# A change to a kernel

A Trainium2 kernel in raw Bass. Each change is traced through the code before it is run; then its result is given, and at the end why.

## The inputs

From the reference program:

~~~python
kernel_name = 'mk_conv_preact_d4_conv_nchw16_29c659'
~~~

The reference program's inputs, by name, type and shape:

~~~text
x: float32 [1, 16, 2048, 2048]
L0_conv_weights: float32 [15, 16, 16]
L0_conv_bias: float32 [15]
L1_conv_weights: float32 [15, 16, 16]
L1_conv_bias: float32 [15]
L2_conv_weights: float32 [15, 16, 16]
L2_conv_bias: float32 [15]
L3_conv_weights: float32 [15, 16, 16]
L3_conv_bias: float32 [15]
~~~

## The kernel

This version passes the check below. Parts that the changes do not touch are left out, as marked.

~~~python
import itertools
from contextlib import ExitStack
import numpy as np
import concourse.bass as bass
from concourse import mybir
LAYERS = 4
CH = 16
BLK = 128
PAIR = 2 * CH
SUB = 4
RANGE = 64
WROWS = 2
WIDE = PAIR * WROWS
COLS = BLK // WIDE
CHUNKS = RANGE // WROWS
# ... lines 16 to 74 stand in the diff
    for q in range(1, groups // 2):
        out.append([(0, q, SUB * q, n - SUB * q), (n - SUB * q, groups - q, n - SUB * q, SUB * q)])
    return out + [[(0, groups // 2, n // 2, n // 2)]]
def lay_out(x):
# ... lines 79 to 109 stand in the diff
    return np.ascontiguousarray(twos).reshape(count // 2, BLK, 2 * n), np.ascontiguousarray(z[count - 1, :, 0:n // 2])
def put_back(twos_out, half_out, diag_out, n):
    count = len(strips(n))
    o = np.zeros((count, BLK, n), np.float32)
    o[:count - 1] = twos_out.reshape(count // 2, BLK, 2, n).transpose(0, 2, 1, 3).reshape(count - 1, BLK, n)
    o[count - 1, :, 0:n // 2] = half_out
    o = o.reshape(count, SUB, 2, CH, n)
# ... lines 117 to 119 left out
        for at, g, j, width in strip:
# ... lines 121 to 129 left out
    for row, rho, s, d, on_u, on_v in ((U, R_RHO, S_RHO, D_RHO, SAME, SWAP), (V, R_GAM, S_GAM, D_GAM, SWAP, SAME)):
# ... lines 131 to 152 left out
    for row, rho, s in ((U, R_RHO, S_RHO), (V, R_GAM, S_GAM), (E, R_DIA, S_DIA)):
# ... lines 154 to 164 left out
    for row, by in ((E, 1 / n), (B, -1 / n)):
# ... lines 166 to 170 left out
def constants(n):
    eye = np.eye
    part = np.arange(BLK)
    sub_of, half, chan_of = part // PAIR, part // CH % 2, part % CH
    v_half, v_chan = part % WIDE // (CH * WROWS), part // WROWS % CH
    v_sub = part % WROWS * COLS + part // WIDE
    sign = np.where(half == 0, 1., -1.)
# ... lines 178 to 183 left out
    blocks = ((f[:, None] // CH == f // CH) & (f >= 3 * CH)) | ((f[:, None] < 3 * CH) & (f < 3 * CH))
# ... lines 185 to 193 left out
    one = np.ones(BLK)
    pieces = {
        "ident": eye(BLK),
        "terms": np.repeat(np.array([by for part in matrix_terms(n) for _, _, by in part]).T, CH, axis=0),
        "sub": (sub_of[:, None] == np.arange(SUB)).astype(np.float64),
        "v_sub": (v_sub[:, None] == np.arange(SUB)).astype(np.float64),
        "v_own": (part[:, None] % WROWS == np.arange(WROWS)).astype(np.float64),
        "pair": ((v_half * CH + v_chan)[:, None] == np.arange(PAIR)) / n,
# ... lines 202 to 208 stand in the diff
        "feat_scale": np.where(f < 3 * CH, 1., .5)[:, None],
        "energy": same_group * energy[r // CH],
        "energy_mean": same_group * centre[r // CH],
        "centre": eye(ROWS) - same_group * centre[r // CH] * (o < 4 * CH),
# ... lines 213 to 220 left out
    where, at = {}, 0
    blob = np.zeros((BLK, sum(v.shape[1] for v in pieces.values())), np.float32)
    for name, v in pieces.items():
        blob[:v.shape[0], at:at + v.shape[1]] = v
        where[name] = (v.shape[0], at, v.shape[1])
        at += v.shape[1]
    return blob, where
def build(nc, n, v, twos, half, dia, weights, biases, const_f32, twos_out, half_out, out_dia, where):
# ... lines 229 to 240 stand in the diff
    units.insert(HALF_AT, (half_strip,))
    order = [(u, k, q) for u, unit in enumerate(units) for k, q in enumerate(unit)]
    BANK = min(512, n)
    banks = n // BANK
    quarter = n // 4
    ctx = ExitStack()
    with ctx:
        def sb(name, shape, dt=F32):
            return ctx.enter_context(nc.sbuf_tensor(name, shape, dt))
# ... lines 250 to 265 stand in the diff
            d = units[u][0] // 2
            return two_buf[d % TWOS], d % TWOS, d // TWOS
        def stores_of(d):
            return 3 if d == 0 else 2 if d < BY_STRIP else 1
        def stored(d, turn):
            return 16 * (turn if d >= BY_STRIP else turn - 1 + stores_of(d))
# ... lines 272 to 274 left out
        col_sum = sb("col_sum", [BLK, nb, PAIR])
        row_sum = sb("row_sum", [BLK, groups])
        row_term = row_sum
        stage_buf = sb("stage", [BLK, max(2 * REGIONS * (WIDE + MARKS), n)])
        stage = stage_buf[:, 0:2 * REGIONS * (WIDE + MARKS)].rearrange("p (s m w) -> p s m w", s=2, m=REGIONS)
        col_term = stage_buf[:, 0:n]
        shared = sb("shared", [BLK, REGIONS * WIDE + nb * FEATS])
        gram_all = shared[:, 0:REGIONS * WIDE].rearrange("p (m w) -> p m w", m=REGIONS)
# ... lines 283 to 285 left out
        gram = sb("gram", [BLK, WIDE])
        gram_own = sb("gram_own", [BLK, PAIR])
        dia_in = sb("dia_in", [BLK, nb, CH])
# ... lines 289 to 303 left out
        col = sb("col", [ROWS, 8])
        mixer = sb("mixer", [BLK, SUB, PAIR])
        coef = sb("coef", [FEATS, 5, CH])
        coef_t = sb("coef_t", [FEATS, SUB, PAIR])
        krow = sb("krow", [1, CH])
        k_all = rs[0:1, :, :].rearrange("p r f -> p (r f)")[:, 0:BLK]
# ... lines 310 to 320 stand in the diff
        ps = ctx.enter_context(nc.psum_tensor("ps", [BLK, 8, 512], F32))
# ... lines 322 to 348 stand in the diff
        rs_done, ones_done = sem("rs_done"), sem("ones_done")
# ... lines 350 to 355 stand in the diff
        terms_ready, col_term_done, row_term_done = sem("terms_ready"), sem("col_term_done"), sem("row_term_done")
        mixed, finished = sem("mixed"), sem("finished")
        half_mixed, half_finished = sem("half_mixed"), sem("half_finished")
        dia_ready, dia_taken, dia_out = sem("dia_ready"), sem("dia_taken"), sem("dia_out")
        block = ctx.enter_context(nc.Block())
        @block.sync
# ... lines 362 to 374 stand in the diff
            sp.wait_ge(dia_cov_done, 1)
# ... lines 376 to 384 stand in the diff
            for d in range(TWOS, half_strip // 2):
                sp.wait_ge(z_out[d % TWOS], stored(d % TWOS, d // TWOS))
                load(d)
            for s in range(TWOS):
                sp.wait_ge(z_out[s], stored(s, len(range(s, half_strip // 2, TWOS))))
            sp.wait_ge(z_out[TWOS], 16)
            sp.wait_ge(dia_out, 16 * 4)
        @block.gpsimd
        def _(pool):
            own = [0]
            def link(ins):
                own[0] += 1
# ... lines 397 to 429 stand in the diff
                by = c("terms")
                pool.wait_ge(weights_in, 16)
                pool.wait_ge(const_in, 16)
                pool.wait_ge(mean_cleared, 1)
                link(nc.gpsimd.memset(step_m[0:ROWS], 0.0))
                yield
                for i, (o, k, _) in enumerate(step_terms):
# ... lines 437 to 444 stand in the diff
                    j = len(step_terms) + i
# ... lines 446 to 470 stand in the diff
            while left:
                dst = gram_all[:, 0:left, 0:WIDE] if left > 1 else gram[:, :].unsqueeze(1)
                link(nc.gpsimd.tensor_tensor(dst, gram_all[:, 0:left, 0:WIDE], gram_all[:, left:2 * left, 0:WIDE], ALU.add))
                left //= 2
            g3 = gram[:, :].rearrange("p (c a) -> p c a", a=WROWS)
            link(nc.gpsimd.tensor_tensor(g3, g3, c("v_own").unsqueeze(1).to_broadcast([BLK, PAIR, WROWS]), ALU.mult))
            link(nc.gpsimd.tensor_tensor(gram_own[:, :], g3[:, :, 0], g3[:, :, 1], ALU.add))
            nc.gpsimd.tensor_tensor(rs[:, 0, 3 * CH:4 * CH], gram_own[:, 0:CH], gram_own[:, CH:], ALU.add)
            nc.gpsimd.tensor_tensor(rs[:, 1, 4 * CH:], gram_own[:, 0:CH], gram_own[:, CH:], ALU.subtract).then_inc(rs_done, 1)
            pool.wait_ge(to_pe, 1)
            nc.gpsimd.memset(ones, 1.0).then_inc(ones_done, 1)
        @block.scalar
        def _(act):
# ... lines 484 to 500 stand in the diff
                    act.wait_ge(const_in, 16)
                    act.wait_ge(matrices_in, 1)
# ... lines 503 to 509 stand in the diff
                act.wait_ge(from_pe, 4 * layer + 5)
                nc.scalar.activation(col[:, 4:5], ps[0:ROWS, 2, 0:1], ACT.Sqrt, bias=c("eps")).then_inc(root_out, 1)
            root(0)
            act.wait_ge(f2_ready, 1)
            for b in range(banks):
                last = nc.scalar.activation(f2[:, b * BANK:(b + 1) * BANK], ps[0:FEATS, 4 + b, 0:BANK], ACT.Copy,
                                            scale=c("feat_scale"))
            last.then_inc(f2_done, 1)
            for layer in range(1, LAYERS):
                root(layer)
            for b in range(banks):
                act.wait_ge(terms_ready, 2 + b)
                nc.scalar.activation(col_term[:, b * BANK:(b + 1) * BANK], ps[:, 4 + b, 0:BANK],
                                     ACT.Copy).then_inc(col_term_done, 1)
            for p, (u, k, q) in enumerate(order):
                buf, s, _ = home(u)
# ... lines 526 to 533 left out
                elif k == len(units[u]) - 1:
                    act.wait_ge(finished, p + 1)
                    act.dma_start(half_out if s == TWOS else twos_out[units[u][0] // 2], buf).then_inc(z_out[s], 16)
# ... lines 537 to 541 left out
        def _(dve):
            own = [0]
            def link(ins):
                own[0] += 1
# ... lines 546 to 572 stand in the diff
                    nc.vector.tensor_copy(step_mean[96:97, :, 0:4 * CH],
                                          beta[96:97].unsqueeze(2).to_broadcast([1, LAYERS, 4 * CH]))
                    link(nc.vector.memset(rs[:, :, :], 0.0))
                    link(nc.vector.memset(normed[:, :], 0.0))
# ... lines 577 to 583 stand in the diff
            dve.wait_ge(sum_added, len(tiles))
            dve.wait_ge(from_pe, 1)
            by_row = ps[:, 0, 0:nb * PAIR].rearrange("p (b c) -> p b c", c=PAIR)
            nc.vector.scalar_tensor_tensor(f1[:, :, 0:CH], col_sum[:, :, CH:], 1.0 / n, by_row[:, :, 0:CH],
                                           ALU.mult, ALU.add)
            link(nc.vector.scalar_tensor_tensor(f1[:, :, CH:2 * CH], col_sum[:, :, 0:CH], 1.0 / n, by_row[:, :, CH:],
                                                ALU.mult, ALU.add))
            nc.vector.tensor_reduce(feat_sum[:, 0:2 * CH], f1[:, :, 0:2 * CH].rearrange("p b c -> p c b"), AX.X,
                                    ALU.add).then_inc(to_pe, 1)
            dve.wait_ge(to_pe, 1)
            dve.wait_ge(from_pe, 2)
# ... lines 595 to 598 left out
            tt(f1[:, :, 4 * CH:], f1[:, :, 0:CH], f1[:, :, CH:2 * CH], ALU.subtract).then_inc(to_pe, 1)
# ... lines 600 to 603 left out
            nc.vector.tensor_scalar(m80[:, 1, 3 * CH:4 * CH], mean[0:1, 0:CH], 2.0 * n, None,
                                    ALU.mult).then_inc(to_pe, 1)
            dve.wait_ge(from_pe, 3)
# ... lines 607 to 609 left out
            tt(phi[:, :], phi[:, :], dia_cov[:, :], ALU.add).then_inc(to_pe, 1)
            for layer in range(LAYERS):
                done = 4 * layer + 3
                dve.wait_ge(from_pe, done + 1)
                nc.vector.tensor_copy(col[:, 0:1], ps[0:ROWS, 0, 0:1]).then_inc(dve_own, 1)
                tt(prod[:, :], state[:, 0:FEATS], ps[0:ROWS, 1, 0:FEATS], ALU.mult).then_inc(dve_own, 1)
# ... lines 616 to 619 left out
                nc.vector.tensor_reduce(col[:, 2:3], prod[:, :], AX.X, ALU.add).then_inc(to_pe, 1)
                dve.wait_ge(from_pe, done + 2)
# ... lines 622 to 627 left out
                tt(normed[0:ROWS, FEATS + layer:FEATS + layer + 1], col[:, 0:1], col[:, 6:7], ALU.mult).then_inc(to_pe, 1)
                dve.wait_ge(from_pe, done + 3)
                tt(state_t[:, :], state_t[:, :], ps[0:FEATS, 0, 256:256 + ROWS], ALU.add).then_inc(to_pe, 1)
                dve.wait_ge(from_pe, done + 4)
                if layer < LAYERS - 1:
                    tt(state[:, :], state[:, :], ps[0:ROWS, 3, 0:FEATS + 1], ALU.add).then_inc(to_pe, 1)
                else:
                    own[0] += 1
                    tt(mean_row[:, :], mean_row[:, :], ps[0:1, 6, 0:ROWS], ALU.add).then_inc(dve_own, 1)
# ... lines 637 to 643 left out
            nc.vector.tensor_copy(coef_t[:, :, :], coef[:, 0:2].rearrange("f h c -> f (h c)").unsqueeze(1).to_broadcast(
                [FEATS, SUB, PAIR])).then_inc(to_pe, 1)
            dve.wait_ge(from_pe, pe_out + 1)
            link(tt(krow[:, :], mean_row[:, U_], ps[0:1, 2, 0:CH], ALU.subtract))
            nc.vector.tensor_copy(k_all.rearrange("z (r c) -> z r c", c=CH),
                                  krow[:, :].unsqueeze(1).to_broadcast([1, BLK // CH, CH])).then_inc(to_pe, 1)
            tt(mixer[:, :, :], ps[:, 0, 0:PAIR].unsqueeze(1).to_broadcast([BLK, SUB, PAIR]),
               sub.unsqueeze(2).to_broadcast([BLK, SUB, PAIR]), ALU.mult).then_inc(to_pe, 1)
            dve.wait_ge(terms_ready, 1)
            link(nc.vector.tensor_copy(k_col[:, :], ps[:, 2, 64:65]))
            nc.vector.tensor_scalar(row_term[:, :], ps[:, 3, 0:groups], k_col[:, :], None, ALU.add).then_inc(row_term_done, 1)
            dve.wait_ge(row_term_done, 1)
            dve.wait_ge(col_term_done, banks // 2)
            for p, (u, k, q) in enumerate(order):
                buf, first = strip_buf(u, k), 4 * (p % 2)
                acc = ps[:, first:first + banks, 0:BANK]
                if p == 0:
                    dve.wait_ge(half_mixed, 1)
                    nc.vector.scalar_tensor_tensor(
                        buf[:, 0:n // 2].rearrange("p (b w) -> p b w", w=BANK), acc[:, 0:banks // 2], row_term[:, 0:1],
                        col_term[:, 0:n // 2].rearrange("p (b w) -> p b w", w=BANK), ALU.add,
                        ALU.add).then_inc(half_finished, 1)
                    dve.wait_ge(col_term_done, banks)
                dve.wait_ge(mixed, p + 1)
                for at, g, j, width in todo[q] if p else [(n // 2, 0, n // 2, n // 2)]:
                    done = 0
                    while done < width:
                        b, off = divmod(at + done, BANK)
                        rest = width - done
                        if off == 0 and rest >= BANK:
                            wide = rest // BANK
                            ins = nc.vector.scalar_tensor_tensor(
# ... lines 676 to 680 left out
                        else:
                            piece = min(BANK - off, rest)
                            ins = nc.vector.scalar_tensor_tensor(
# ... lines 684 to 687 left out
                if q == half_strip:
                    dve.wait_ge(dia_ready, 1)
                    for m in range(4):
                        last = nc.vector.tensor_copy(dia_sb[32 * m:32 * m + CH, :],
                                                     ps[32 * m:32 * m + CH, first + 3, 0:quarter])
                    last.then_inc(dia_taken, 1)
# ... lines 694 to 747 stand in the diff
            spin(14)
            pe.wait_ge(to_pe, 2)
            cov = ps[0:FEATS, 3, 0:FEATS]
            for b in range(nb):
                mm(cov, f1[:, b], f1[:, b], start=b == 0, stop=False)
# ... lines 753 to 758 left out
            mm(cov, c("gram_q"), rs[:, 1], start=False, stop=True).then_inc(from_pe, 1)
            spin(6)
            for layer in range(LAYERS):
# ... lines 762 to 765 left out
                mm(ps[0:ROWS, 0, 0:1], c("centre"), state[:, FEATS:], start=True, stop=True).then_inc(from_pe, 1)
                if layer == 0:
                    pe.wait_ge(gram_staged, len(spans))
# ... lines 769 to 776 left out
                mm(ps[0:ROWS, 2, 0:1], c("energy_mean"), col[:, 1:2], start=False, stop=True).then_inc(from_pe, 1)
                if layer:
                    spin(7, 7)
                else:
                    for b in range(nb):
                        last = nc.tensor.transpose(ps[0:FEATS, 4 + b * BLK // BANK, b * BLK % BANK:b * BLK % BANK + BLK],
                                                   f1[:, b], ident)
                    last.then_inc(f2_ready, 1)
                pe.wait_ge(to_pe, ready + 2)
                mean_col = normed[:, FEATS + layer:FEATS + layer + 1]
                mm(ps[0:FEATS, 0, 256:256 + ROWS], normed[0:ROWS, 0:FEATS], step_m[0:ROWS, layer],
                   start=True, stop=True).then_inc(from_pe, 1)
                if layer < LAYERS - 1:
                    mm(ps[0:ROWS, 3, 0:FEATS], step_m[0:ROWS, layer], normed[0:ROWS, 0:FEATS], start=True, stop=True)
                    mm(ps[0:ROWS, 3, FEATS:FEATS + 1], step_mean[:, layer], mean_col, start=True,
                       stop=True).then_inc(from_pe, 1)
                else:
                    mm(ps[0:1, 6, 0:ROWS], mean_col, step_mean[:, layer], start=False, stop=True).then_inc(from_pe, 1)
# ... lines 795 to 801 left out
            mm(ps[:, 0, CH:PAIR], c("spread_nq"), state_t[:, Q_], start=False, stop=True).then_inc(from_pe, 1)
# ... lines 803 to 808 left out
            mm(ps[:, 2, 64:65], k_all, one, start=True, stop=True).then_inc(terms_ready, 1)
# ... lines 810 to 815 left out
            for p, (u, k, q) in enumerate(order):
                buf, first = strip_buf(u, k), 4 * (p % 2)
                _, s, turn = home(u)
# ... lines 819 to 825 left out
                pe.wait_ge(z_in[s], 16 * (turn + 1))
                for at in range(0, width, BANK):
                    piece = min(BANK, width - at)
                    last = mm(ps[:, first + at // BANK, 0:piece], mixer[:, :, :].rearrange("p a m -> p (a m)"),
                              buf[:, at:at + piece], start=True, stop=True)
                    if p == 0 and at + BANK == n // 2:
                        last.then_inc(half_mixed, 1)
# ... lines 833 to 835 left out
                last.then_inc(mixed, 1)
                if q == half_strip:
                    pe.wait_ge(ones_done, 1)
                    for m in range(4):
                        dst = ps[32 * m:32 * m + CH, first + 3, 0:quarter]
                        mm(dst, state_t[:, E_], f2[:, m * quarter:(m + 1) * quarter], start=True, stop=False)
                        last = mm(dst, mean_row[:, E_], ones[:, 0:quarter], start=False, stop=True)
                    last.then_inc(dia_ready, 1)
# ... lines 844 to 850 stand in the diff
        aps[name] = nc.dram_tensor(name, a.shape, mybir.dt.from_np(a.dtype), kind="ExternalInput").ap()
        return aps[name]
    x = np.asarray(x)
    n = x.shape[2]
    nb = n // BLK
    blob, where = constants(n)
# ... lines 857 to 860 left out
    half = dram("half_in", half_in)
# ... lines 862 to 873 left out
~~~

## The check

Each version is built for the chip and then run in the instruction-level simulator with its race detector on. The run must end, and the outputs must be finite and agree with the reference within bounds. A version can fail by a data race, a semaphore race, a deadlock, NaN or inf, wrong values, a read of memory that it has not written, or a refusal by the build. The simulator fills memory that was never written with NaN and refuses most reads of bytes that still belong to an earlier tile.

## Change 1, to the kernel above

~~~diff
--- before.py
+++ after.py
@@ -16,59 +16,55 @@
 REGIONS = CHUNKS // COLS
 BANK_REGIONS = 4
 MARKS = 2
-DATA = PAIR * SUB
-EIGHT = 2 * DATA + MARKS * COLS
-VW = RANGE // SUB // 2 * EIGHT
+SPAN = 2 * RANGE
+PAIR_DATA = PAIR * SPAN
+PAIR_SLOT = PAIR_DATA + SPAN
+HALF = RANGE // 2
 QUAD = 4
-DIA_TURN = 3
+DIA_TURN = 4
 PLACE_FROM = 8
 HALF_AT = 16
 BY_STRIP = 2
-V_SLOTS = 2 * QUAD
+PAIR_SLOTS = QUAD
 ROWS = 6 * CH
 FEATS = 5 * CH
 EPS = 1e-5
 U_, V_, E_, B_, P_, Q_ = (slice(CH * k, CH * k + CH) for k in range(6))
 (D_DIA, D_GAM, D_TRACE, D_RHO, D_TOTAL, R_DIA, SWAP, R_GAM, SAME, S_DIA, S_GAM, ALL_TRACE, R_RHO, S_RHO,
  ALL_TOTAL) = range(15)
-def quads(n):
+def groups_of_tiles(n):
     nb = n // BLK
-    plain = {2 * J + e: [[(0, BLK, 2 * J + e, (J + k) % nb, False)] for k in range(1, nb // 2 + (J < nb // 2))]
-             for J in range(nb) for e in range(2)}
-    high, low = list(range(nb // 2)), list(range(nb // 2, nb))
-    mixed = nb // 4
-    couples = list(zip(high[:mixed], low[:mixed]))
-    for side in (high[mixed:], low[mixed:]):
-        couples += list(zip(side[0::2], side[1::2]))
-    split, pure, odd = [], {}, []
-    for J, K in couples:
-        ranges = (2 * J, 2 * J + 1, 2 * K, 2 * K + 1)
-        count = [len(plain[r]) for r in ranges]
-        def left(xyz):
-            x, y, z = xyz
-            return (count[0] - x - y, count[1] - 3 + x, count[2] - z, count[3] - 6 + z + y)
-        xyz = next(p for p in itertools.product(range(QUAD), repeat=3)
-                   if min(left(p)) >= 0 and sum(k % QUAD > 0 for k in left(p)) == 1)
-        x, y, z = xyz
-        tri = [[(0, 64, 2 * b, b, True), (64, BLK, 2 * b + 1, b, True)] for b in (J, K)]
-        rect = [(64, BLK, 2 * J, J, False), (0, 64, 2 * K + 1, K, False)]
-        for special, (r, use), (s, other) in ((tri[0], (2 * J, x), (2 * J + 1, 3 - x)),
-                                              (rect, (2 * J, y), (2 * K + 1, 3 - y)),
-                                              (tri[1], (2 * K, z), (2 * K + 1, 3 - z))):
-            split.append([special] + [plain[r].pop() for _ in range(use)] + [plain[s].pop() for _ in range(other)])
-        for r in ranges:
-            while len(plain[r]) >= QUAD:
-                pure.setdefault(r // 2, []).append([plain[r].pop() for _ in range(QUAD)])
-            if plain[r]:
-                odd.append(plain[r])
-    odd.sort(key=len)
-    split += [odd[k] + odd[-1 - k] for k in range(len(odd) // 2)]
-    last = max(pure, key=lambda b: len(pure[b]))
-    return split + [g for b in pure if b != last for g in pure[b]] + pure[last], last, len(pure[last])
-def pair_tiles(n):
-    return [tile for group in quads(n)[0] for tile in group]
-def quad_ranges(n):
-    return [list(dict.fromkeys(piece[2] for tile in group for piece in tile)) for group in quads(n)[0]]
+    parts = BLK // HALF
+    def plain_tile(p, g, k):
+        return [(0, BLK, h, (2 * p + h) * BLK + HALF * g, (2 * p + h + k) % nb, 0) for h in range(2)]
+    def diagonal(up, low, at):
+        return [piece for h in range(2)
+                for piece in ((at, BLK, h, (2 * up + h) * BLK + at, 2 * up + h, 1),
+                              (0, at, h, (2 * low + h) * BLK + at - HALF, 2 * low + h, -1)) if piece[0] < piece[1]]
+    plain = {parts * p + g: [plain_tile(p, g, k) for k in range(1, nb // 2 + (2 * p < nb // 2))]
+             for p in range(nb // 2) for g in range(parts)}
+    couples = [(nb // 4 + i, i) for i in range(nb // 4)]
+    out = [([diagonal(up, low, BLK) for up, low in two], [parts * low + parts - 1 for _, low in two])
+           for two in (couples[:2], couples[2:])]
+    for up, low in couples:
+        plain[parts * up].append(diagonal(up, low, 0))
+    mixed = {g: [([diagonal(up, low, HALF * g)] + [plain[parts * up + g].pop() for _ in range(QUAD - 1)],
+                  [parts * up + g, parts * low + g - 1]) for up, low in couples] for g in range(1, parts)}
+    late = parts * couples[-1][0] + parts - 2
+    pure = [([plain[r].pop() for _ in range(QUAD)], [r, r])
+            for r in [r for r in plain if r < late or r > late + 1] + [late, late + 1] for _ in range(len(plain[r]) // QUAD)]
+    for one, two in zip(mixed[1], mixed[2]):
+        out += [one, two]
+    for k, one in enumerate(mixed[3]):
+        out += [one, pure[k]]
+    return out + pure[len(mixed[3]):], late
+def column_cuts(tile, nb):
+    cuts = []
+    for lo, hi, half, _, J, _ in tile:
+        if half == 0:
+            for a, b in [(lo, 2 * lo), (2 * lo, hi)] if hi - lo > lo > 0 else [(lo, hi)]:
+                cuts += [(a, b, 0, 2, J)] if J + 1 < nb else [(a, b, 0, 1, J), (a, b, 1, 2, 0)]
+    return cuts
 def strips(n):
     groups = n // SUB
     out = [[(0, 0, 0, n)]]
@@ -79,31 +75,23 @@
     n = x.shape[2]
     x = x[0]
     xt = np.ascontiguousarray(x.transpose(0, 2, 1))
-    tiles = pair_tiles(n)
-    v = np.zeros((len(tiles), BLK, RANGE // SUB // 2, EIGHT), np.float32)
-    row = np.arange(RANGE)[:, None]
-    first_of = (0, DATA + MARKS * COLS)
-    ranges = quad_ranges(n)
+    tiles = [tile for tiles, _ in groups_of_tiles(n)[0] for tile in tiles]
+    v = np.zeros((len(tiles) // 2, BLK, PAIR, 2, 2, HALF), np.float32)
     for t, tile in enumerate(tiles):
-        for lo, hi, r, J, half in tile:
-            at = DATA + COLS * ranges[t // QUAD].index(r)
-            v[t, lo:hi, :, at:at + COLS] = 1.0
-            i, j = row + r * RANGE, J * BLK + np.arange(lo, hi)[None]
+        for lo, hi, half, first, J, side in tile:
+            i, j = first + np.arange(HALF)[:, None], J * BLK + np.arange(lo, hi)[None]
             for h, a in enumerate((x, xt)):
-                blk = a[:, r * RANGE:(r + 1) * RANGE, J * BLK + lo:J * BLK + hi]
-                if half:
-                    blk = np.where((i <= j if h == 0 else i < j)[None], blk, np.float32(0))
-                blk = blk.reshape(CH, RANGE // SUB // 2, 2, SUB, hi - lo).transpose(4, 1, 2, 0, 3)
-                for e in range(2):
-                    at = first_of[e] + h * CH * SUB
-                    v[t, lo:hi, :, at:at + CH * SUB] = blk[:, :, e].reshape(hi - lo, RANGE // SUB // 2, CH * SUB)
+                blk = a[:, first:first + HALF, J * BLK + lo:J * BLK + hi]
+                if side:
+                    kept = side * (j - i) >= (0 if h == 0 else 1)
+                    blk = np.where(kept[None], blk, np.float32(0))
+                v[t // 2, lo:hi, h * CH:(h + 1) * CH, half, t % 2] = blk.transpose(2, 0, 1)
     z = np.zeros((len(strips(n)), SUB, 2, CH, n), np.float32)
     for q, strip in enumerate(strips(n)):
         for at, g, j, width in strip:
             for h, a in enumerate((x, xt)):
                 z[q, :, h, :, at:at + width] = a[:, SUB * g:SUB * g + SUB, j:j + width].transpose(1, 0, 2)
-    v = v.reshape(len(tiles) // 2, 2, BLK, VW).transpose(0, 2, 1, 3)
-    return np.ascontiguousarray(v).reshape(len(tiles) // 2, BLK, 2 * VW), *as_units(z.reshape(len(strips(n)), BLK, n))
+    return v.reshape(len(tiles) // 2, BLK, PAIR_DATA), *as_units(z.reshape(len(strips(n)), BLK, n))
 def as_units(z):
     count, _, n = z.shape
     twos = z[:count - 1].reshape(count // 2, 2, BLK, n).transpose(0, 2, 1, 3)
@@ -202,7 +190,6 @@
         "mean": np.full((BLK, BLK), 1. / n),
         "gram_p": gram_place(3 * CH, one),
         "gram_q": gram_place(4 * CH, v_sign),
-        "dia_scale": np.broadcast_to(np.where(f < 4 * CH, 1., -1.) / (2. * n * n), (BLK, FEATS)),
         "blocks": blocks,
         "eps": np.full((ROWS, 1), EPS),
         "block_scale": blocks * np.where(f < 3 * CH, 1. / n, -.5 / n),
@@ -229,12 +216,12 @@
     F32 = mybir.dt.float32
     ALU, ACT, AX = mybir.AluOpType, mybir.ActivationFunctionType, mybir.AxisListType
     nb = n // BLK
-    sums = n // 2 // PAIR
+    sums = n // 2 // (2 * PAIR)
     groups = n // SUB
     per_block = BLK // SUB
-    tiles = pair_tiles(n)
-    spans = quad_ranges(n)
-    _, late_block, late_quads = quads(n)
+    spans, late_range = groups_of_tiles(n)
+    tiles = [tile for group, _ in spans for tile in group]
+    late_quads = 2
     todo = strips(n)
     half_strip = len(todo) - 1
     units = [(2 * d, 2 * d + 1) for d in range(half_strip // 2)]
@@ -250,16 +237,18 @@
         def sem(name):
             return ctx.enter_context(nc.semaphore(name))
         Z_OWN = 15
-        early = sb("early", [BLK, V_SLOTS * VW])
+        early = sb("early", [BLK, PAIR_SLOTS * PAIR_SLOT])
         ring_own = sb("ring_own", [BLK, Z_OWN, n])
-        vbuf = early[:, :].rearrange("p (s w) -> p s w", s=V_SLOTS)
+        marks = early[:, :].rearrange("p (s w) -> p s w", s=PAIR_SLOTS)[:, :, PAIR_DATA:].rearrange(
+            "p s (m e r) -> p s m e r", e=2, m=MARKS)
         own_twos = (Z_OWN - 1) // 2
-        spread = ring_own[:, 2 * own_twos - 1, :].rearrange("p (g a) -> p g a", a=SUB)
-        after = min(V_SLOTS * VW // n, 8) // 2
+        spread = ring_own[:, 2 * own_twos - 1, :].rearrange("p (h g l) -> p h g l", h=WROWS, l=COLS)
+        after = PAIR_SLOTS
         TWOS = own_twos + after
         half_buf = ring_own[:, Z_OWN - 1, 0:n // 2]
         two_buf = [ring_own[:, 2 * s:2 * s + 2, :].rearrange("p s w -> p (s w)") for s in range(own_twos)]
-        two_buf += [early[:, 2 * (after - 1 - k) * n:2 * (after - k) * n] for k in range(after)]
+        last_pairs = range(len(tiles) // 2 - after, len(tiles) // 2)
+        two_buf += [early[:, d % PAIR_SLOTS * PAIR_SLOT:d % PAIR_SLOTS * PAIR_SLOT + 2 * n] for d in last_pairs]
         def home(u):
             if units[u] == (half_strip,):
                 return half_buf, TWOS, 0
@@ -310,11 +299,12 @@
         k_col = sb("k_col", [BLK, 1])
         ones = col_sum[0:1, :, :].rearrange("p b c -> p (b c)")
         early_size = LAYERS * 16 * CH + 2 * nb * FEATS
-        early_slots = -(-(early_size + n // 2 + sums * PAIR) // n)
+        early_slots = -(-(early_size + n // 2 + sums * 2 * PAIR) // n)
         early_use = ring_own[:, Z_OWN - early_slots:, :].rearrange("p s w -> p (s w)")
-        part_sum = ring_own[:, Z_OWN - 1, n // 2:n // 2 + sums * PAIR].rearrange("p (s c) -> p s c", c=PAIR)
+        part_sum = ring_own[:, Z_OWN - 1, n // 2:n // 2 + sums * 2 * PAIR].rearrange("p (s h c) -> p s h c", h=2, c=PAIR)
         at = LAYERS * 15 * CH
         wt = early_use[0:ROWS, 0:at].rearrange("p (k l o) -> p k l o", l=LAYERS, k=15)
+        dia_both = early_use[:, at:at + 2 * nb * FEATS]
         dia2 = early_use[:, at:at + nb * FEATS].rearrange("p (b f) -> p b f", f=FEATS)
         dia2s = early_use[:, at + nb * FEATS:at + 2 * nb * FEATS].rearrange("p (b f) -> p b f", f=FEATS)
         part_w = early_use[0:ROWS, at + 2 * nb * FEATS:at + 2 * nb * FEATS + LAYERS * CH].rearrange("p (l o) -> p l o", l=LAYERS)
@@ -322,27 +312,23 @@
         def regions(q):
             half = ps[:, q % 2 * 4:q % 2 * 4 + 4, 0:BANK_REGIONS * (WIDE + MARKS)]
             return half.rearrange("p b (m w) -> p b m w", m=BANK_REGIONS)
-        late = slice(late_block * per_block, (late_block + 1) * per_block)
+        late = slice(late_range * REGIONS, (late_range + 2) * REGIONS)
         dia_acc = ps[0:FEATS, 0, 512 - FEATS:512]
         def c(name):
             rows, at, width = where[name]
             return const[0:rows, at:at + width]
         ident, sub = c("ident"), c("sub")
-        def chunk(s, k, marked):
-            eight, odd = divmod(k // COLS, 2)
-            at = DATA if odd and marked else DATA + MARKS * COLS if odd else 0
-            wide = WIDE + MARKS if marked else WIDE
-            first = s * VW + eight * EIGHT + at
-            return early[:, first:first + wide * COLS].rearrange("p (e b) -> p e b", b=COLS)[:, :, k % COLS]
-        def pairs_of(s):
-            got = vbuf[:, s]
-            return bass.AP(got.tensor, got.offset, [list(got.ap[0]), [SUB, PAIR], [EIGHT, RANGE // SUB // 2],
-                                                    [DATA + MARKS * COLS, 2], [1, SUB]])
-        v_in = [sem(f"v_in{s}") for s in range(V_SLOTS // 2)]
+        def chunk(s, e, k, marked):
+            got = early[:, s * PAIR_SLOT:(s + 1) * PAIR_SLOT].rearrange("p (i r) -> p i r", r=RANGE)
+            return got[:, 0:WIDE + MARKS if marked else WIDE, e * HALF + k]
+        def rows_of(s, e):
+            got = early[:, s * PAIR_SLOT:s * PAIR_SLOT + PAIR_DATA]
+            return got.rearrange("p (c h e r) -> p c h e r", h=WROWS, e=2, r=HALF)[:, :, :, e]
+        v_in = [sem(f"v_in{s}") for s in range(PAIR_SLOTS)]
         z_in = [sem(f"z_in{s}") for s in range(TWOS + 1)]
         z_out = [sem(f"z_out{s}") for s in range(TWOS + 1)]
         const_in, dia_loaded, weights_in = sem("const_in"), sem("dia_loaded"), sem("weights_in")
-        dia_scaled, dia_multiplied, dia_cov_done = sem("dia_scaled"), sem("dia_multiplied"), sem("dia_cov_done")
+        dia_multiplied, dia_cov_done = sem("dia_multiplied"), sem("dia_cov_done")
         gram_done, summed, sum_added = sem("gram_done"), sem("summed"), sem("sum_added")
         gram_staged, gram_added, rows_added = sem("gram_staged"), sem("gram_added"), sem("rows_added")
         spread_early, spread_late = sem("spread_early"), sem("spread_late")
@@ -350,6 +336,7 @@
         matrices_in, biases_in = sem("matrices_in"), sem("biases_in")
         mean_cleared = sem("mean_cleared")
         dia_cleared, dia_built = sem("dia_cleared"), sem("dia_built")
+        marks_set, marks_ready = sem("marks_set"), sem("marks_ready")
         pool_own, dve_own = sem("pool_own"), sem("dve_own")
         to_pe, from_pe = sem("to_pe"), sem("from_pe")
         f2_ready, f2_done, root_out = sem("f2_ready"), sem("f2_done"), sem("root_out")
@@ -362,13 +349,13 @@
         def _(sp):
             def load(d):
                 sp.dma_start(two_buf[d % TWOS], twos[d]).then_inc(z_in[d % TWOS], 16)
-            for t in range(0, len(tiles), 2):
-                s = t % V_SLOTS
-                if t >= V_SLOTS:
-                    sp.wait_ge(gram_done, t - V_SLOTS + 2)
-                    sp.wait_ge(summed, t - V_SLOTS + 2)
-                sp.dma_start(early[:, s * VW:(s + 2) * VW], v[t // 2]).then_inc(v_in[s // 2], 16)
-                if t == V_SLOTS - 2:
+            for d in range(len(tiles) // 2):
+                s = d % PAIR_SLOTS
+                if d >= PAIR_SLOTS:
+                    sp.wait_ge(gram_done, 2 * (d - PAIR_SLOTS + 1))
+                    sp.wait_ge(summed, 2 * (d - PAIR_SLOTS + 1))
+                sp.dma_start(early[:, s * PAIR_SLOT:s * PAIR_SLOT + PAIR_DATA], v[d]).then_inc(v_in[s], 16)
+                if d == PAIR_SLOTS - 1:
                     sp.dma_start(const[:, :], const_f32).then_inc(const_in, 16)
                     sp.dma_start(dia_in[:, :, :], dia).then_inc(dia_loaded, 16)
             sp.wait_ge(matrices_in, 1)
@@ -376,9 +363,9 @@
             for d in range(own_twos - 1):
                 load(d)
             sp.dma_start(half_buf, half).then_inc(z_in[TWOS], 16)
-            sp.wait_ge(gram_done, len(tiles))
-            sp.wait_ge(summed, len(tiles))
-            for d in range(own_twos, TWOS):
+            for d, pair in zip(range(own_twos, TWOS), last_pairs):
+                sp.wait_ge(gram_done, 2 * (pair + 1))
+                sp.wait_ge(summed, 2 * (pair + 1))
                 load(d)
             sp.wait_ge(from_pe, 1)
             load(own_twos - 1)
@@ -397,33 +384,34 @@
                 ins.then_inc(pool_own, 1)
                 pool.wait_ge(pool_own, own[0])
             def add_quad(q):
-                got = stage[:, q % 2].rearrange("p (m e) w -> p m e w", e=2)
-                total = gram_all[:, :, 0:WIDE].rearrange("p (m e) w -> p m e w", e=2)
+                got = stage[:, q % 2]
                 pool.wait_ge(gram_staged, q + 1)
                 if q:
                     pool.wait_ge(rows_added, q)
-                for k, r in enumerate(spans[q]):
-                    rows = row_sum[:, r * REGIONS:(r + 1) * REGIONS].rearrange("p (m e) -> p m e", e=2)
-                    for e in range(2):
-                        last = nc.gpsimd.tensor_tensor(rows[:, :, e], rows[:, :, e],
-                                                       got[:, :, e, k if e else WIDE + k], ALU.add)
+                for mark, r in enumerate(spans[q][1]):
+                    rows = row_sum[:, r * REGIONS:(r + 1) * REGIONS]
+                    last = nc.gpsimd.tensor_tensor(rows, rows, got[:, :, WIDE + mark], ALU.add)
+                    if mark < MARKS - 1:
+                        link(last)
                 last.then_inc(rows_added, 1)
                 if q == len(spans) - 1:
                     pool.wait_ge(rows_added, len(spans))
                     pool.wait_ge(matrices_in, 1)
-                    nc.gpsimd.tensor_tensor(spread[:, late], row_sum[:, late].unsqueeze(2).to_broadcast([BLK, per_block, SUB]),
-                                            c("v_sub").unsqueeze(1).to_broadcast([BLK, per_block, SUB]),
-                                            ALU.mult).then_inc(spread_late, 1)
+                    for h in range(WROWS):
+                        last = nc.gpsimd.tensor_tensor(
+                            spread[:, h, late], row_sum[:, late].unsqueeze(2).to_broadcast([BLK, 2 * REGIONS, COLS]),
+                            c("v_sub")[:, COLS * h:COLS * h + COLS].unsqueeze(1).to_broadcast([BLK, 2 * REGIONS, COLS]), ALU.mult)
+                    last.then_inc(spread_late, 1)
                 if q:
                     pool.wait_ge(gram_added, q)
-                for e in range(2):
-                    at = MARKS if e else 0
-                    last = nc.gpsimd.tensor_tensor(total[:, :, e], total[:, :, e], got[:, :, e, at:at + WIDE], ALU.add)
+                for m in (0, REGIONS // 2):
+                    total = gram_all[:, m:m + REGIONS // 2]
+                    last = nc.gpsimd.tensor_tensor(total, total, got[:, m:m + REGIONS // 2, 0:WIDE], ALU.add)
                 last.then_inc(gram_added, 1)
             link(nc.gpsimd.memset(gram_all[:, :, :], 0.0))
             link(nc.gpsimd.memset(col_sum[:, :, :], 0.0))
             link(nc.gpsimd.memset(row_sum[:, :], 0.0))
-            nc.gpsimd.memset(dia2[:, :, :], 0.0).then_inc(dia_cleared, 1)
+            nc.gpsimd.memset(dia_both, 0.0).then_inc(dia_cleared, 1)
             pool.wait_ge(dia_cleared, 1)
             def matrices():
                 step_terms, more_terms = matrix_terms(n)
@@ -437,8 +425,7 @@
                     dst = step_m[0:ROWS, :, o * CH:(o + 1) * CH]
                     link(nc.gpsimd.tensor_scalar(part_w, wt[:, k], by[:, i:i + 1], None, ALU.mult))
                     link(nc.gpsimd.tensor_tensor(dst, dst, part_w, ALU.add))
-                    if i % 2:
-                        yield
+                    yield
                 link(nc.gpsimd.tensor_copy(step_mean[0:ROWS], step_m[0:ROWS]))
                 yield
                 for i, (o, k, _) in enumerate(more_terms):
@@ -446,25 +433,41 @@
                     dst = step_mean[0:ROWS, :, o * CH:(o + 1) * CH]
                     link(nc.gpsimd.tensor_scalar(part_w, wt[:, k], by[:, j:j + 1], None, ALU.mult))
                     link(nc.gpsimd.tensor_tensor(dst, dst, part_w, ALU.add))
-                    if i % 2:
-                        yield
+                    yield
                 nc.gpsimd.drain().then_inc(matrices_in, 1)
             between = matrices()
             for t, tile in enumerate(tiles):
                 pool.wait_ge(summed, t + 1)
                 if t:
                     pool.wait_ge(sum_added, t)
-                blocks = list(dict.fromkeys(piece[3] for piece in tile))
-                for J in blocks:
-                    lo = min(piece[0] for piece in tile if piece[3] == J)
-                    hi = max(piece[1] for piece in tile if piece[3] == J)
-                    last = nc.gpsimd.tensor_tensor(col_sum[lo:hi, J], col_sum[lo:hi, J], part_sum[lo:hi, t % sums], ALU.add)
+                cuts = column_cuts(tile, nb)
+                for lo, hi, h, end, J in cuts:
+                    to = col_sum[lo:hi, J:J + end - h]
+                    last = nc.gpsimd.tensor_tensor(to, to, part_sum[lo:hi, t % sums, h:end], ALU.add)
+                    if (lo, hi, h, end, J) != cuts[-1]:
+                        link(last)
                 last.then_inc(sum_added, 1)
+                if t == 3:
+                    pool.wait_ge(sum_added, 4)
+                    pool.wait_ge(gram_done, 4)
+                    link(nc.gpsimd.memset(marks[:, 0:2, 0], 1.0))
+                    link(nc.gpsimd.memset(marks[:, 0:2, 1], 0.0))
+                    link(nc.gpsimd.memset(marks[0:2 * HALF, 0, 0, 0], 0.0))
+                    link(nc.gpsimd.memset(marks[0:2 * HALF, 0, 1, 0], 1.0))
+                    nc.gpsimd.drain().then_inc(marks_ready, 1)
+                if t == 8 * DIA_TURN - 2:
+                    pool.wait_ge(sum_added, t + 1)
+                    pool.wait_ge(gram_done, 8 * DIA_TURN - 3)
+                    link(nc.gpsimd.memset(marks[0:3 * HALF, 2, 0, 0], 0.0))
+                    link(nc.gpsimd.memset(marks[0:3 * HALF, 2, 1, 0], 1.0))
+                    nc.gpsimd.drain().then_inc(marks_ready, 1)
                 if t >= PLACE_FROM:
                     pool.wait_ge(sum_added, t + 1)
                     next(between, None)
+                if t == QUAD + 1:
+                    add_quad(0)
                 if t % QUAD == 1 and t > QUAD:
-                    add_quad(t // QUAD - 1)
+                    add_quad(t // QUAD)
             add_quad(len(spans) - 1)
             pool.wait_ge(gram_added, len(spans))
             left = REGIONS // 2
@@ -484,17 +487,19 @@
             act.dma_start(wt[:, :, :, :].rearrange("p k l o -> p (k l o)"), weights).then_inc(weights_in, 16)
             act.dma_start(bias_sb[96:97, :, :].rearrange("p l k -> p (l k)"), biases).then_inc(biases_in, 16)
             for q in range(len(spans)):
-                act.wait_ge(gram_done, QUAD * (q + 1))
+                act.wait_ge(gram_done, QUAD * q if q else 2)
                 if q >= 2:
                     act.wait_ge(gram_added, q - 1)
                 nc.scalar.activation(stage[:, q % 2].rearrange("p (b m) w -> p b m w", m=BANK_REGIONS),
                                      regions(q), ACT.Copy).then_inc(gram_staged, 1)
-                if q == 1:
+                if q == QUAD:
                     act.wait_ge(dia_loaded, 16)
                     act.wait_ge(dia_cleared, 1)
-                    for first in (3 * CH, 4 * CH):
+                    for first, sign in ((3 * CH, 1), (4 * CH, -1)):
                         nc.scalar.activation(dia2[:, :, first:first + CH], dia_in[:, :, :], ACT.Copy).then_inc(dia_built, 1)
-                if q == DIA_TURN * 2 - 1:
+                        nc.scalar.activation(dia2s[:, :, first:first + CH], dia_in[:, :, :], ACT.Copy,
+                                             scale=sign / (2. * n * n)).then_inc(dia_built, 1)
+                if q == DIA_TURN * 2 + 1:
                     act.wait_ge(dia_multiplied, 1)
                     nc.scalar.activation(dia_cov[:, :], dia_acc, ACT.Copy).then_inc(dia_cov_done, 1)
                 if q == len(spans) - 2:
@@ -503,7 +508,7 @@
                     act.wait_ge(rows_added, len(spans) - late_quads)
                     for a in range(SUB):
                         for first, end in [p for p in ((0, late.start), (late.stop, groups)) if p[0] < p[1]]:
-                            last = nc.scalar.activation(spread[:, first:end, a], row_sum[:, first:end], ACT.Copy,
+                            last = nc.scalar.activation(spread[:, a // COLS, first:end, a % COLS], row_sum[:, first:end], ACT.Copy,
                                                         scale=c("v_sub")[:, a:a + 1])
                     last.then_inc(spread_early, 1)
             def root(layer):
@@ -546,27 +551,30 @@
                 ins.then_inc(dve_own, 1)
                 dve.wait_ge(dve_own, own[0])
             tt = nc.vector.tensor_tensor
+            link(nc.vector.memset(marks, 0.0))
+            for s in range(2):
+                nc.vector.memset(marks[:, s, 0, 0], 1.0)
+                nc.vector.memset(marks[:, s, 1, 1], 1.0)
+            link(nc.vector.memset(marks[:, 2:4, 0], 1.0))
+            nc.vector.memset(marks[0:HALF, 2, 0, 0], 0.0)
+            nc.vector.memset(marks[0:HALF, 2, 1, 0], 1.0).then_inc(marks_set, 1)
             for t in range(len(tiles)):
-                s = t % V_SLOTS
-                dve.wait_ge(v_in[s // 2], 16 * (t // V_SLOTS + 1))
+                s, e = t // 2 % PAIR_SLOTS, t % 2
+                dve.wait_ge(v_in[s], 16 * (t // 2 // PAIR_SLOTS + 1))
                 if t >= sums:
                     dve.wait_ge(sum_added, t - sums + 1)
-                nc.vector.tensor_reduce(
-                    part_sum[:, t % sums],
-                    pairs_of(s), AX.XYZ, ALU.add).then_inc(summed, 1)
-                if t == 12:
+                nc.vector.tensor_reduce(part_sum[:, t % sums].rearrange("p h c -> p c h"), rows_of(s, e), AX.X,
+                                        ALU.add).then_inc(summed, 1)
+                if t == 20:
                     dve.wait_ge(const_in, 16)
                     dve.wait_ge(dia_loaded, 16)
-                    dve.wait_ge(dia_built, 2)
-                    tt(dia2s[:, :, :], dia2[:, :, :], c("dia_scale").unsqueeze(1).to_broadcast([BLK, nb, FEATS]),
-                       ALU.mult).then_inc(dia_scaled, 1)
                     nc.vector.tensor_copy(f1[:, :, 2 * CH:3 * CH], dia_in[:, :, :])
                     nc.vector.tensor_reduce(feat_sum[:, 2 * CH:], dia_in[:, :, :].rearrange("p b c -> p c b"), AX.X, ALU.add)
                     nc.vector.tensor_copy(state[:, 0:FEATS], c("state"))
                     link(nc.vector.tensor_copy(state_t[:, :], c("state_t")))
                 if t == 1:
                     nc.vector.memset(step_mean[96:97], 0.0).then_inc(mean_cleared, 1)
-                if t == 16:
+                if t == 32:
                     dve.wait_ge(biases_in, 16)
                     dve.wait_ge(mean_cleared, 1)
                     link(nc.vector.tensor_reduce(beta[96:97], bias_sb[96:97], AX.X, ALU.add))
@@ -577,7 +585,7 @@
                     nc.vector.memset(normed[96:97, FEATS:], 1.0)
                     nc.vector.memset(m80[:, :, :], 0.0)
                     link(nc.vector.memset(mean_row[:, :], 0.0))
-                if t == 8 * DIA_TURN:
+                if t == 48:
                     dve.wait_ge(dia_cov_done, 1)
                     link(tt(dia_cov[:, :], dia_cov[:, :], c("blocks"), ALU.mult))
             dve.wait_ge(matrices_in, 1)
@@ -694,54 +702,63 @@
         @block.tensor
         def _(pe):
             mm = nc.tensor.matmul
-            def quad(parity, turn):
-                for slot in range(QUAD * parity, QUAD * parity + QUAD):
-                    opens, closes = slot % QUAD == 0, slot % QUAD == QUAD - 1
-                    if slot % 2 == 0:
-                        pe.wait_ge(v_in[slot // 2], 16 * (turn + 1))
-                    for k in range(CHUNKS):
-                        m, lane = k // COLS, k % COLS * WIDE
-                        last = mm(regions(parity)[lane:lane + WIDE, m // BANK_REGIONS, m % BANK_REGIONS],
-                                  chunk(slot, k, False), chunk(slot, k, True),
-                                  start=opens and m % BANK_REGIONS == 0,
-                                  stop=closes and m % BANK_REGIONS == BANK_REGIONS - 1)
-                    last.then_inc(gram_done, 1)
-            quad(0, 0)
-            quad(1, 0)
+            def tile(parity, s, e, opens, closes):
+                for k in range(CHUNKS):
+                    m, lane = k // COLS, k % COLS * WIDE
+                    last = mm(regions(parity)[lane:lane + WIDE, m // BANK_REGIONS, m % BANK_REGIONS],
+                              chunk(s, e, k, False), chunk(s, e, k, True),
+                              start=opens and m % BANK_REGIONS == 0,
+                              stop=closes and m % BANK_REGIONS == BANK_REGIONS - 1)
+                last.then_inc(gram_done, 1)
+            def two_pairs(parity, loads):
+                for k, s in enumerate((0, 1) if parity else (2, 3)):
+                    pe.wait_ge(v_in[s], 16 * loads)
+                    for e in range(2):
+                        tile(parity, s, e, k == e == 0, k == e == 1)
             def turns(first, end):
                 with pe.Fori(first, end) as turn:
-                    pe.wait_ge(gram_staged, 2 * turn - 1)
-                    quad(0, turn)
-                    pe.wait_ge(gram_staged, 2 * turn)
-                    quad(1, turn)
-            turns(1, DIA_TURN)
-            pe.wait_ge(gram_staged, 2 * DIA_TURN - 1)
-            pe.wait_ge(dia_scaled, 1)
+                    pe.wait_ge(gram_staged, 2 * turn + 1)
+                    two_pairs(0, turn + 1)
+                    pe.wait_ge(marks_ready, 1)
+                    pe.wait_ge(gram_staged, 2 * turn + 2)
+                    two_pairs(1, turn + 2)
+            pe.wait_ge(marks_set, 1)
+            for s in range(2):
+                pe.wait_ge(v_in[s], 16)
+                for e in range(2):
+                    tile(s, s, e, e == 0, e == 1)
+            turns(0, DIA_TURN)
+            pe.wait_ge(marks_ready, 2)
+            pe.wait_ge(gram_staged, 2 * DIA_TURN + 1)
+            pe.wait_ge(dia_built, 4)
             for b in range(nb):
                 last = mm(dia_acc, dia2s[:, b], dia2[:, b], start=b == 0, stop=b == nb - 1)
             last.then_inc(dia_multiplied, 1)
             pe.wait_ge(dia_cov_done, 1)
-            turns(DIA_TURN, len(spans) // 2)
+            turns(DIA_TURN, len(spans) // 2 - 1)
             moving = const[:, 0:192].bitcast(mybir.dt.bfloat16)
             def spin(count, bank=1):
                 for _ in range(count):
                     mm(ps[:, bank, BLK:512], moving[:, 0:BLK], moving, start=True, stop=True)
-            def by_rows(b):
-                for h in range(2):
-                    first = b * per_block + h * per_block // 2
-                    last = mm(ps[64 * h:64 * h + 64, 0, b * PAIR:(b + 1) * PAIR],
-                              spread[:, first:first + per_block // 2].rearrange("p g a -> p (g a)"),
-                              c("pair"), start=True, stop=True)
-                return last
+            def by_rows(b, half):
+                first = b // 2 * 2 * per_block + half * per_block
+                return mm(ps[64 * half:64 * half + 64, 0, b * PAIR:(b + 1) * PAIR],
+                          spread[:, b % 2, first:first + per_block].rearrange("p g l -> p (g l)"), c("pair"),
+                          start=True, stop=True)
             one = ident[0:1, 0:1]
             pe.wait_ge(gram_staged, len(spans) - 1)
             pe.wait_ge(spread_early, 1)
+            last_rows = [(b, half) for half in range(2) for b in range(nb)
+                         if (b // 2 * 2 + half) * per_block == late.start]
             for b in range(nb):
-                if b != late_block:
-                    by_rows(b)
+                for half in range(2):
+                    if (b, half) not in last_rows:
+                        by_rows(b, half)
             spin(4)
             pe.wait_ge(spread_late, 1)
-            by_rows(late_block).then_inc(from_pe, 1)
+            for b, half in last_rows:
+                last = by_rows(b, half)
+            last.then_inc(from_pe, 1)
             spin(11)
             pe.wait_ge(to_pe, 1)
             mm(ps[:, 2, 0:3 * CH], c("mean"), feat_sum[:, :], start=True, stop=True).then_inc(from_pe, 1)
@@ -844,7 +861,7 @@
 def kernel(x, **inputs):
     import concourse.bacc as bacc
     from concourse.bass_utils import run_bass_kernel_spmd
-    nc = bacc.Bacc("TRN2", target_bir_lowering=False, num_devices=1, dynamic_dma_scratch_size=1024)
+    nc = bacc.Bacc("TRN2", target_bir_lowering=False, num_devices=1, dynamic_dma_scratch_size=512)
     arrays, aps = {}, {}
     def dram(name, a):
         arrays[name] = a
~~~

### Trace

1. Hunks in order.
- Constants: PAIR_DATA = 32·128 = 4096, PAIR_SLOT = 4224, HALF = 32, DIA_TURN 4, PAIR_SLOTS 4.
- `quads` becomes `groups_of_tiles` and `column_cuts`; `lay_out` packs two tiles per slot.
- `dia_scale` is dropped.
- `early`, `marks`, `spread`, `two_buf` and `part_sum` are re-cut; `dia_both` is new.
- `chunk`, `rows_of` and per-slot `v_in` are new; `dia_scaled` goes, `marks_set` and `marks_ready` come.
- SP loads, GpSimd adds, ACT staging, DVE sums and PE loops follow; DMA scratch falls from 1024 to 512.

2. Sizes. `couples[:2], couples[2:]` and `first = 4 * (p % 2)` with `banks` fit n = 2048: nb 16, groups 512, REGIONS 16. Ranges p<4 hold 8 plain tiles, p≥4 hold 7. First groups: 2 of 2 tiles. Mixed: 12 of 4. Pure: 12 (up, g≥1, 7−3=4 left) + 8 (up, g=0, 7+1) + 32 (low) = 52. Spans 66, tiles 260, pairs 130. late = 4·7+2 = 30, and ranges 30 and 31 each leave one pure group, the last two, which agrees with `late_quads = 2`.

3. Does the diagonal cover everything once? Up blocks take rows at..at+31 with columns at..127 and j≥i; low blocks take rows at−32..at−1 with columns 0..at−1 and j≤i, including at = 128 in the first two groups. `kept` uses a strict comparison for the transposed half. Every cell of each diagonal block is met once as x or xt. Closed.

4. Slot layout. `v[..., PAIR, 2, 2, HALF]` is (c, half, e, r); `rows_of` uses `(c h e r)`, and `chunk` views 66 rows of 64 and takes `e * HALF + k`. Rows 64 and 65 start at 4096 and 4160, the same bytes as `marks[m, e, r]`. The SP DMA writes only 0..4095 of the slot. They agree.

5. PE turns against slots. Span 0 is pair 0 (slot 0), span 1 pair 1 (slot 1); turn 0 runs span 2 on slots 2,3 with load 1, then span 3 on slots 0,1 with load 2. Turn 31 runs spans 64 and 65 with loads 32 and 33: pairs 126..129, and slot 0's pair 128 is its 33rd load. Staging waits: span 2 needs `gram_staged` 1, span 3 needs 2, span 64 needs 63. ACT waits 2, 4, 8, ..., 260; the counts match the 2-tile groups.

6. Are marks right and written before use? DVE zeros all, sets mark 0 for e=0 and mark 1 for e=1 in slots 0,1, and splits slot 2 at partition 32; `marks_set` gates PE. Spans 2,4,6,8 are mixed g=1, spans 3,5,7,9 mixed g=2, spans 10,12,14,16 mixed g=3. GpSimd at t=3 sets slots 0,1 and splits slot 0 at 64, after `gram_done` 4. PE waits `marks_ready` 1 before span 3. Pure groups have labels `[r, r]`, so a leftover split still adds to the full row sum. Dependent memsets are linked. Values are right.

7. The second mark rewrite looks suspicious: GpSimd at t=30 waits only `8 * DIA_TURN - 3` = 29, while tile 29 also sits in slot 2. Does PE still read those bytes? Span 8 has tiles 28..31; tile 28 is e=0 and is finished at count 29. The memsets index e=0 only, columns 0..31 of each mark row, while tile 29 reads 32..63. Disjoint. PE waits `marks_ready` 2 before span 10. The suspicion falls.

8. Deadlock. ACT span q waits `gram_added` q−1, that is add_quad(q−2) at t = 4(q−2)+1, needing sums through pair 2q−4, whose load needs `gram_done` 4q−14. PE can reach that. t=5 runs add_quad(0) and (1); t=9 runs (2); t=257 runs (64). At t=30, `gram_done` 29 needs `gram_staged` 7, hence add_quad(4) at t=17. DVE t=48 waits `dia_cov_done`: ACT q=9 needs add_quad(7) at t=29, and pairs through 17 need only `summed` 28. `matrices()` now yields per term; 252 calls start at t=8. The list lengths are in left-out lines. No cycle in the printed ones.

9. Column adds. Half 1's block is J+1 modulo 16; J=15 splits into two cuts. Diagonal J is even, at most 14. Cut (32,128) becomes (32,64) and (64,128); (96,128) and (64,128) stay, so start partitions are legal. `part_sum` has 16 slots of 64 floats, 1024..2047 of ring slot 14, beside `half_buf` in 0..1023. DVE waits `sum_added` t−15 before reuse.

10. Row placement. The partition is (lane, c, half) and `v_sub` = 2·half + lane; `spread[:, h, g, l]` receives exactly that. `by_rows` takes 32 entries × 2 lanes = 64 rows for block b. `late` is 480..512; `last_rows` gives b = 14 and 15, half 1. All other reads lie below 480, written by ACT after `rows_added` 64. `spread_late` is signalled by the second of two GpSimd adds; the Trainium skill says a core starts the next Pool instruction after its own share of the last, and both adds keep to the same partitions, so the second's completion covers the first.

11. Diagonal covariance. GpSimd clears 2560 floats through `dia_both`; ACT at q=4 writes columns 48..79 of both tensors with ±1/(2n²), matching the removed constant, and raises `dia_built` to 4. The matmul comes after span 8 was staged (`gram_staged` 9), into bank 0 columns 432..511. The skill's PSUM page states that a starting matmul clears the bank's bits over its quadrants; no group is open there, and span 10 starts anew only after `dia_cov_done`. Spread's overlap with `dia2s` is written later than that.

12. Bank starts. `opens` at m%4 == 0 gives one start per bank for each 64-partition lane, and distinct quadrants are cleared; `k == e == 0` marks only the first tile of a span.

13. Final reuse. `last_pairs` 126..129 map to slots 2,3,0,1, and SP waits `gram_done` and `summed` 254..260 before overwriting 4096 floats each. The marks beyond stay untouched.

14. Space. `early` grows 256 floats (1024 B), constants shrink 320 B, and the scratch argument falls by 512; if that counts bytes per partition, net growth is 192 B. The full total cannot be formed from the printed lines. The visible DMAs come from SP and ACT, whose descriptors the skill says do not use the GpSimd ring. DVE `memset(marks)` has four free dims, as many as the removed `pairs_of`.

15. Weighing. No fault survives. The riskiest new access is the slot 2 mark rewrite at t=30, closed by `gram_done` 29 with the e=0 index. The residual risk is the SBUF margin. The forecast is that the version passes.

Verdict before the run: it passes the check (chance of passing: 82 in 100).

### Result

The version passed the check. It also gave the right result on a Trainium2 chip.

## Why change 1 passed

A near version failed with a data race:

~~~text
RaceCondition: Serialization hazard (Pool instruction with Q7 core 2 reading SBUF partitions 32-47 then Pool instruction with Q7 core 0 reading SBUF partitions 32-47): the earlier instruction is Pool instruction #21 and engine Pool is only synchronized with Pool instructions through #18 when the current instruction issues; two Q7 cores both reading, or both writing, the same 16 SBUF partitions at the same time can corrupt data and hang the Pool engine (seen on trn2 hardware). Make the Pool engine wait for the earlier instruction's completion before it issues the current one.
Earlier instruction:
[cut]
~~~

From that version to this one:

~~~diff
--- before.py
+++ after.py
@@ -456,5 +456,4 @@
                     link(nc.gpsimd.memset(marks[0:2 * HALF, 0, 1, 0], 1.0))
                     nc.gpsimd.drain().then_inc(marks_ready, 1)
-                    add_quad(0)
                 if t == 8 * DIA_TURN - 2:
                     pool.wait_ge(sum_added, t + 1)
@@ -466,4 +465,6 @@
                     pool.wait_ge(sum_added, t + 1)
                     next(between, None)
+                if t == QUAD + 1:
+                    add_quad(0)
                 if t % QUAD == 1 and t > QUAD:
                     add_quad(t // QUAD)
@@ -475,7 +476,7 @@
                 link(nc.gpsimd.tensor_tensor(dst, gram_all[:, 0:left, 0:WIDE], gram_all[:, left:2 * left, 0:WIDE], ALU.add))
                 left //= 2
-            g3 = gram[:, :].rearrange("p (a c) -> p a c", a=WROWS)
-            link(nc.gpsimd.tensor_tensor(g3, g3, c("v_own").unsqueeze(2).to_broadcast([BLK, WROWS, PAIR]), ALU.mult))
-            link(nc.gpsimd.tensor_tensor(gram_own[:, :], g3[:, 0], g3[:, 1], ALU.add))
+            g3 = gram[:, :].rearrange("p (c a) -> p c a", a=WROWS)
+            link(nc.gpsimd.tensor_tensor(g3, g3, c("v_own").unsqueeze(1).to_broadcast([BLK, PAIR, WROWS]), ALU.mult))
+            link(nc.gpsimd.tensor_tensor(gram_own[:, :], g3[:, :, 0], g3[:, :, 1], ALU.add))
             nc.gpsimd.tensor_tensor(rs[:, 0, 3 * CH:4 * CH], gram_own[:, 0:CH], gram_own[:, CH:], ALU.add)
             nc.gpsimd.tensor_tensor(rs[:, 1, 4 * CH:], gram_own[:, 0:CH], gram_own[:, CH:], ALU.subtract).then_inc(rs_done, 1)
~~~

The easiest break is GpSimd's order between full-width adds and column adds whose operands start at partition 32. The message gives the rule: two Pool cores may not read the same 16 partitions unless Pool waits for the earlier instruction's completion.

From t = 4 on, each diagonal tile leads its four-tile group, so it falls at t = 4, 8, 12, ... A split at 32 makes its first cut (32, 64), where core 0 serves partitions 32-47. In a gram add from partition 0, core 2 serves them.

The near version ran `add_quad(0)` inside `if t == 3:`. The next add, at t = 4, waits only for `summed` and `sum_added`, and no wait covers `gram_added`. Likely #18 is the linked first row add and #21 the second gram add, which fits "only synchronized ... through #18".

Here `if t == QUAD + 1:` puts it at t = 5, followed by `add_quad(1)`. Tiles 6 and 7 start at partition 0. At t = 8, `pool.wait_ge(sum_added, t)` needs tile 7's add complete on every core. Each core takes its instructions in order, so the earlier gram adds are complete too. Later calls, at t % 4 == 1, have the same distance. Cuts within a tile are separated by `link(last)`.

The trace in hindsight. The forecast was right, but the deciding risk was not closed. Step 9 followed the cuts from partition 32 only as far as "start partitions are legal"; no step compared which Pool core serves 32-47 in neighbouring instructions. Step 10 used core ownership only for the two spread instructions, which it calls adds although the code multiplies (`ALU.mult`).

Step 8 is false in "add_quad(q−2) at t = 4(q−2)+1" for q = 2: `add_quad(0)` runs at t = 5, not 1, as the same step says later. Its no-cycle finding survives. Step 11 is loose in "both tensors with ±1/(2n²)": only `dia2s` is scaled, and `dia2` gets a plain copy.

The other counts hold on recount: 66 spans, 260 tiles, 252 calls, `gram_done` 29. Step 14's space total and step 8's term lists rested on left-out lines; the pass settles the SBUF margin and the absence of a deadlock.

To carry over. When GpSimd adds on partition sub-ranges are mixed with full-width ones, work out which core serves each 16 partitions from every operand's start, and find the completion wait between neighbours whose starts differ. Recheck this when a block of GpSimd work moves to another loop trip.
